# Attention tail and final layer norm: last unit's denominators summed on TensorE, base normalisation moved from VectorE to GpSimd

A Trainium2 kernel in raw Bass, reviewed for correctness before it was run.

## The reference

~~~python
import numpy as np
import jax
import jax.numpy as jnp
def _softmax(x, axis=-1):
    return jax.nn.softmax(x, axis=axis)
def _gelu(x):
    return jax.nn.gelu(x, approximate=True)
def _silu(x):
    return jax.nn.silu(x)
def _sigmoid(x):
    return jax.nn.sigmoid(x)
def _layernorm(x, axis=-1, eps=1e-05):
    m = jnp.mean(x, axis=axis, keepdims=True)
    v = jnp.var(x, axis=axis, keepdims=True)
    return (x - m) / jnp.sqrt(v + eps)
def _scatter_add(tgt, idx, src, axis=0):
    return tgt.at[idx].add(src)
def _segment_sum(src, seg, n):
    return jax.ops.segment_sum(src, seg, n)
kernel_name = 'mk_prb_d1_jaxref_r8_8176f8'
def setup_inputs(seed: int=0):
    np.random.seed(seed)
    _w = jnp.asarray
    def _L0_attn_setup():
        import jax, jax.numpy as jnp
        import numpy as np
        B, S, D, H, DH = (4, 256, 128, 16, 64)
        SCALE = 1.0 / DH ** 0.5
        LN_EPS = 1e-05
        def _layer_norm(x, gamma, beta):
            mu = jnp.mean(x, axis=-1, keepdims=True)
            var = jnp.mean(jnp.square(x - mu), axis=-1, keepdims=True)
            return gamma * (x - mu) * jax.lax.rsqrt(var + LN_EPS) + beta
        key = jax.random.key(seed)
        ks = jax.random.split(key, 5)
        h = jax.random.normal(ks[0], (B, S, D), dtype=jnp.float32)
        Wq = SCALE * jax.random.normal(ks[1], (D, H * DH), dtype=jnp.float32)
        Wk = SCALE * jax.random.normal(ks[2], (D, H * DH), dtype=jnp.float32)
        Wv = SCALE * jax.random.normal(ks[3], (D, H * DH), dtype=jnp.float32)
        Wo = SCALE * jax.random.normal(ks[4], (H * DH, D), dtype=jnp.float32)
        gamma = jnp.ones((D,), dtype=jnp.float32)
        beta = jnp.zeros((D,), dtype=jnp.float32)
        return {'h': h, 'Wq': Wq, 'Wk': Wk, 'Wv': Wv, 'Wo': Wo, 'gamma': gamma, 'beta': beta}
    _L0_attn_in = _L0_attn_setup()
    def _L0_ffn_setup():
        import jax, jax.numpy as jnp
        import numpy as np
        D_MODEL, D_FF, N_EXPERTS, TOP_K = (128, 256, 8, 2)
        B, S = (2, 256)
        key = jax.random.key(seed)
        ks = jax.random.split(key, 6)
        sd = 1.0 / np.sqrt(D_MODEL)
        sf = 1.0 / np.sqrt(D_FF)
        return {'x': jax.random.normal(ks[0], (B, S, D_MODEL), jnp.float32), 'router_w': jax.random.normal(ks[1], (N_EXPERTS, D_MODEL), jnp.float32) * sd, 'gate_w': jax.random.normal(ks[2], (N_EXPERTS, D_MODEL, D_FF), jnp.float32) * sd, 'gate_b': jnp.zeros((N_EXPERTS, D_FF), jnp.float32), 'up_w': jax.random.normal(ks[3], (N_EXPERTS, D_MODEL, D_FF), jnp.float32) * sd, 'up_b': jnp.zeros((N_EXPERTS, D_FF), jnp.float32), 'down_w': jax.random.normal(ks[4], (N_EXPERTS, D_FF, D_MODEL), jnp.float32) * sf, 'down_b': jnp.zeros((N_EXPERTS, D_MODEL), jnp.float32)}
    _L0_ffn_in = _L0_ffn_setup()
    _d = {'L0_attn_h': _L0_attn_in['h'], 'L0_attn_Wq': _L0_attn_in['Wq'], 'L0_attn_Wk': _L0_attn_in['Wk'], 'L0_attn_Wv': _L0_attn_in['Wv'], 'L0_attn_Wo': _L0_attn_in['Wo'], 'L0_attn_gamma': _L0_attn_in['gamma'], 'L0_attn_beta': _L0_attn_in['beta'], 'L0_ffn_router_w': _L0_ffn_in['router_w'], 'L0_ffn_gate_w': _L0_ffn_in['gate_w'], 'L0_ffn_gate_b': _L0_ffn_in['gate_b'], 'L0_ffn_up_w': _L0_ffn_in['up_w'], 'L0_ffn_up_b': _L0_ffn_in['up_b'], 'L0_ffn_down_w': _L0_ffn_in['down_w'], 'L0_ffn_down_b': _L0_ffn_in['down_b']}
    _x0 = _d['L0_attn_h']
    _d['L0_attn_h'] = jax.random.normal(jax.random.fold_in(jax.random.key(seed), 1), (4, 512, 128), dtype=_x0.dtype)
    del _x0
    return _d
def reference(L0_attn_h, L0_attn_Wq, L0_attn_Wk, L0_attn_Wv, L0_attn_Wo, L0_attn_gamma, L0_attn_beta, L0_ffn_router_w, L0_ffn_gate_w, L0_ffn_gate_b, L0_ffn_up_w, L0_ffn_up_b, L0_ffn_down_w, L0_ffn_down_b):
    def _L0_attn_ref(h, Wq, Wk, Wv, Wo, gamma, beta):
        import jax, jax.numpy as jnp
        import numpy as np
        B, S, D, H, DH = (4, 256, 128, 16, 64)
        SCALE = 1.0 / DH ** 0.5
        LN_EPS = 1e-05
        def _layer_norm(x, gamma, beta):
            mu = jnp.mean(x, axis=-1, keepdims=True)
            var = jnp.mean(jnp.square(x - mu), axis=-1, keepdims=True)
            return gamma * (x - mu) * jax.lax.rsqrt(var + LN_EPS) + beta
        b, s, d = h.shape
        q = (h @ Wq).reshape(b, s, H, DH)
        k = (h @ Wk).reshape(b, s, H, DH)
        v = (h @ Wv).reshape(b, s, H, DH)
        scores = jnp.einsum('bind,bjnd->bijn', q, k) * SCALE
        probs = jax.nn.softmax(scores, axis=2)
        attn_vec = jnp.einsum('bijn,bjnd->bind', probs, v).reshape(b, s, H * DH)
        attn_out = attn_vec @ Wo
        return _layer_norm(h + attn_out, gamma, beta)
    def _L0_ffn_ref(x, router_w, gate_w, gate_b, up_w, up_b, down_w, down_b):
        import jax, jax.numpy as jnp
        import numpy as np
        D_MODEL, D_FF, N_EXPERTS, TOP_K = (128, 256, 8, 2)
        B, S = (2, 256)
        b, s, d = x.shape
        xf = x.reshape(b * s, d)
        n = xf.shape[0]
        router_logits = xf @ router_w.T
        probs = jax.nn.softmax(router_logits, axis=-1)
        topv, topi = jax.lax.top_k(probs, TOP_K)
        mask = jnp.zeros_like(probs).at[jnp.arange(n)[:, None], topi].set(1.0)
        probs = probs * mask
        probs = probs / (probs.sum(axis=-1, keepdims=True) + 1e-09)
        g = jnp.einsum('nd,edf->nef', xf, gate_w) + gate_b
        u = jnp.einsum('nd,edf->nef', xf, up_w) + up_b
        h = jax.nn.silu(g) * u
        expert_out = jnp.einsum('nef,efd->ned', h, down_w) + down_b
        y = jnp.einsum('ne,ned->nd', probs, expert_out)
        return y.reshape(b, s, d)
    x = L0_attn_h
    xn = _layernorm(x, axis=-1)
    x = x + _L0_attn_ref(xn, L0_attn_Wq, L0_attn_Wk, L0_attn_Wv, L0_attn_Wo, L0_attn_gamma, L0_attn_beta) + _L0_ffn_ref(xn, L0_ffn_router_w, L0_ffn_gate_w, L0_ffn_gate_b, L0_ffn_up_w, L0_ffn_up_b, L0_ffn_down_w, L0_ffn_down_b)
    return x
_drawn_inputs = setup_inputs
def setup_inputs(seed=0):
    import zlib
    import numpy as np
    out = dict(_drawn_inputs(seed))
    spreads = {'L0_attn_gamma': (1.0, 0.2),
     'L0_attn_beta': (0.0, 0.1),
     'L0_ffn_gate_b': (0.0, 0.339),
     'L0_ffn_up_b': (0.0, 0.336),
     'L0_ffn_down_b': (0.0, 0.1)}
    factors = {}
    for name, (base, spread) in spreads.items():
        noise = np.random.default_rng([zlib.crc32(name.encode()), seed]).standard_normal(out[name].shape)
        drawn = base * np.exp(spread * noise) if base else spread * noise
        out[name] = jnp.asarray(drawn.astype(out[name].dtype))
    for name, factor in factors.items():
        out[name] = (out[name] * factor).astype(out[name].dtype)
    return out
~~~

## The kernel before

This version passed the check below.

Parts that the change does not touch are left out, as marked.

~~~python
from contextlib import ExitStack
import concourse.bass as bass
from concourse import mybir
ALU = mybir.AluOpType
ACT = mybir.ActivationFunctionType
AX = mybir.AxisListType
F32 = mybir.dt.float32
F32R = mybir.dt.float32r
P = 128
B, S, D = 4, 512, 128
T = B * S
NT = T // P
TB = S // P
DH = 64
NP = 8
E = 8
F = 256
NF = F // P
EPS = 1e-5
SCALE = DH ** -0.5
def layer_kernel(nc: bass.Bass, x, wq, wk, wv, wo, gamma, beta, router_w,
                 gate_w, gate_b, up_w, up_b, down_w, down_b, out):
    xr = x.rearrange("b (t p) d -> p (b t) d", p=P)
    outr = out.rearrange("b (t p) d -> p (b t) d", p=P)
    with ExitStack() as ctx:
        def sb(name, shape, dt=F32):
            return ctx.enter_context(nc.sbuf_tensor(name, shape, dt))
        def sem(name):
            return ctx.enter_context(nc.semaphore(name))
# ... lines 30 to 91 left out
        psum = ctx.enter_context(nc.psum_tensor("psum", [P, 8, 512], F32))
# ... lines 93 to 141 left out
        scores_ready = sem("scores_ready")
        probs_ready = sem("probs_ready")
        v_copied = [sem(f"v_copied{par}") for par in range(2)]
        part_sums = sem("part_sums")
        sums_ready = sem("sums_ready")
        pv_done = sem("pv_done")
        den_ready = sem("den_ready")
        log_ready = sem("log_ready")
        guess_ready = sem("guess_ready")
        inv_ready = sem("inv_ready")
        o_ready = sem("o_ready")
        wo_ready = sem("wo_ready")
        share_copied = sem("share_copied")
        added = sem("added")
        w_loaded = [sem(f"w_loaded{par}") for par in range(2)]
        w_parted = sem("w_parted")
        bias_set = sem("bias_set")
        gate_ready = sem("gate_ready")
        silu_ready = sem("silu_ready")
        hid_ready = sem("hid_ready")
        down_ready = sem("down_ready")
        y_added = sem("y_added")
        base_step = sem("base_step")
        base_var = sem("base_var")
        base_root = sem("base_root")
        normed = sem("normed")
        scaled = sem("scaled")
        out_ready = sem("out_ready")
        stored = sem("stored")
        LAST = NP * B - 1
        def after(pair, b, n):
            return not isinstance(pair, int) or 4 * pair + b >= n
        def walk(eng, unit, hooks=None):
            for b in range(B):
                unit(0, b, 2)
            with eng.Fori(1, NP - 1) as pair:
                for b in range(B):
                    unit(pair, b, 2)
            for b in range(B):
                if hooks and b in hooks:
                    unit(NP - 1, b, min(2, B - 1 - b), hooks[b])
                else:
                    unit(NP - 1, b, min(2, B - 1 - b))
        def following(pair, b, by=1):
            return (pair, b + by) if b + by < B else (pair + 1, b + by - B)
        def preceding(pair, b, by=1):
            return (pair, b - by) if b >= by else (pair - 1, b - by + B)
        block = ctx.enter_context(nc.Block())
        @block.tensor
        def _(pe):
            def turn(b):
                if b >= 2:
                    pe.wait_ge(xt_lo_ready, b - 1)
                for k in range(TB):
                    pe.wait_ge(xn_ready, TB * b + k + 1)
                    mm = pe.transpose(psum[:, turn_bank + b % 2, P * k:P * k + P], xn[:, TB * b + k, :], ident[:, :])
                mm.then_inc(xt_turned, 1)
            def turn_rows():
                pe.wait_ge(rows_loaded, 96)
# ... lines 201 to 203 left out
                for a in range(2):
                    mm = pe.matmul(psum[:, mx_bank, 128 + D * a:128 + D * a + D], ones[0:1, :], grow[:, a, :],
                                   start=True, stop=True)
                mm.then_inc(rows_turned, 1)
            def project_v(tiles):
                for t in tiles:
# ... lines 210 to 212 left out
                    for half in range(2):
# ... lines 214 to 217 left out
                        mm = pe.matmul(bank, xt_lo[:, tok], wv_hi[:, cols], start=False, stop=True)
                    mm.then_inc(v_ready, 1)
            def route_logits():
                pe.wait_ge(xt_copied, B)
                pe.wait_ge(xt_lo_ready, B)
                for t in range(NT):
                    mm = pe.matmul(psum[:, turn_bank, E * t:E * t + E], xt[:, P * t:P * t + P], rwt,
                                   start=True, stop=True)
                mm.then_inc(logits_ready, 1)
            def turn_prob(b):
                if b:
                    pe.wait_ge(probt_kept, b)
                for k in range(TB):
                    mm = pe.transpose(psum[0:E, turn_bank, P * k:P * k + P], prob[:, TB * b + k, :], ident[:, :])
                mm.then_inc(probt_turned, 1)
            def routed_bias(b):
                pe.wait_ge(probt_kept, b + 1)
                if b:
                    pe.wait_ge(bias_kept, b)
                for k in range(TB):
                    mm = pe.matmul(psum[:, turn_bank + 1, P * k:P * k + P], probt[:, P * k:P * k + P],
                                   down_bias[:, :], start=True, stop=True)
                mm.then_inc(bias_ready, 1)
            def project(pair, b):
                u, tok = 4 * pair + b, slice(S * b, S * b + S)
# ... lines 243 to 252 left out
            def scores_for_max(pair, b, js):
                u, par = 4 * pair + b, b % 2
                for j in js:
# ... lines 256 to 258 left out
                    if j >= 2:
                        pe.wait_ge(top_ready, 8 * u + j - 1)
                    pe.matmul(psum[:, mx_bank + j % 2, :], q_stack[0:DH, par, h, P * qt:P * qt + P],
                              k_ones[0:DH, par, h, :], start=True, stop=True).then_inc(top_scores, 1)
            def turn_max(pair, b):
                u, par = 4 * pair + b, b % 2
                pe.wait_ge(top_ready, 8 * u + 8)
                pe.transpose(turned, q_top[:, par, :], ident[:, :]).then_inc(top_turned, 1)
            def scores_stacked(u, par, kt):
                for h in range(2):
                    pe.matmul(psum[:, sc_bank + 2 * (kt % 2) + h, :], k_stack[:, par, h, P * kt:P * kt + P],
                              q_stack[:, par, h, :], start=True, stop=False)
            def scores_rest(u, par, kt):
                for h in range(2):
                    mm = pe.matmul(psum[:, sc_bank + 2 * (kt % 2) + h, :], k_ones[:, par, h, P * kt:P * kt + P],
                                   q_max[:, par, h, :], start=False, stop=True)
                mm.then_inc(scores_ready, 1)
            def values(u, par, kt):
                for h in range(2):
                    mm = pe.matmul(o_psum[DH * h:DH * h + DH, :], v_pair[:, par, kt, DH * h:DH * h + DH],
                                   probs[:, par, kt, h, :], start=(kt == 0), stop=(kt == TB - 1))
                if kt == TB - 1:
                    mm.then_inc(pv_done, 1)
            def denominators(u, u_par):
                pe.wait_ge(sums_ready, u + 1)
                for h in range(2):
                    mm = pe.matmul(den_psum[DH * h:DH * h + DH, :], ones[:, 0:DH], psums[:, u_par, h, :],
                                   start=True, stop=True)
                mm.then_inc(den_ready, 1)
            def output_share(pair, b):
                u, par = 4 * pair + b, b % 2
                pe.wait_ge(o_ready, u + 1)
                for t in range(TB):
                    mm = pe.matmul(o_psum[:, P * t:P * t + P], o_norm[:, P * t:P * t + P],
                                   wo_sb[:, pair, :], start=True, stop=True)
                mm.then_inc(wo_ready, 1)
            def unit(pair, b, left):
                u, par = 4 * pair + b, b % 2
                pe.wait_ge(copied[par], 16 * (u - par) + 32)
                scores_stacked(u, par, 0)
                scores_stacked(u, par, 1)
                pe.wait_ge(max_rows, 32 * u + 32)
                scores_rest(u, par, 0)
                scores_rest(u, par, 1)
                if after(pair, b, 1):
                    pe.wait_ge(o_copied, u)
                if after(pair, b, 2):
                    output_share(*preceding(pair, b, 2))
                if left:
                    scores_for_max(*following(pair, b), range(0, 2))
                if after(pair, b, 1):
                    denominators(u - 1, 1 - par)
                if left:
                    scores_for_max(*following(pair, b), range(2, 3))
                pe.wait_ge(probs_ready, 4 * u + 1)
                scores_stacked(u, par, 2)
                scores_rest(u, par, 2)
                if left:
                    scores_for_max(*following(pair, b), range(3, 5))
                pe.wait_ge(probs_ready, 4 * u + 2)
                scores_stacked(u, par, 3)
                scores_rest(u, par, 3)
# ... lines 321 to 328 left out
                values(u, par, 1)
                pe.wait_ge(probs_ready, 4 * u + 3)
                values(u, par, 2)
                if left:
                    turn_max(*following(pair, b))
                pe.wait_ge(probs_ready, 4 * u + 4)
                values(u, par, 3)
                if left > 1:
                    project(*following(pair, b, 2))
            def gate_up(e, par, blk, c, first):
# ... lines 339 to 342 left out
                for which in range(2):
# ... lines 344 to 346 left out
                    mm = pe.matmul(o, w_hi[par][:, which, f], xt_lo[:, tok], start=False, stop=True)
                mm.then_inc(gate_ready, 1)
            def down(e, par, blk, first):
                n = 4 * e + blk
# ... lines 351 to 353 left out
                for t in range(TB):
                    for c in range(NF):
                        mm = pe.matmul(psum[:, down_bank + blk % 2, P * t:P * t + P],
                                       hid[blk % 2][:, c, P * t:P * t + P], wd[par][:, c, :],
                                       start=(c == 0), stop=(c == NF - 1))
                mm.then_inc(down_ready, 1)
            def expert(e, par, first):
                pe.wait_ge(w_parted, 2 * e + 2)
                for blk in range(B):
                    for c in range(NF):
                        gate_up(e, par, blk, c, first)
                    if blk:
                        down(e, par, blk - 1, first)
                    elif not first:
                        down(e - 1, 1 - par, B - 1, False)
            pe.wait_ge(const_made, 3)
            turn(0)
            turn_rows()
            turn(1)
            pe.wait_ge(wv_split, 1)
            project_v(range(0, 4))
            turn(2)
            pe.wait_ge(rows_kept, 3)
            project(0, 0)
            project_v(range(4, 6))
            turn(3)
            project_v(range(6, 8))
            route_logits()
            scores_for_max(0, 0, range(0, 2))
            for j in range(2, 2 * TB):
                project_v(range(6 + j, 7 + j))
                scores_for_max(0, 0, range(j, j + 1))
            project_v(range(14, 15))
            turn_max(0, 0)
            project_v(range(15, 16))
            project(0, 1)
            pe.wait_ge(prob_ready, 1)
            pe.wait_ge(v_kept, NT)
            walk(pe, unit)
            pe.wait_ge(w_parted, 2)
            gate_up(0, 0, 0, 0, True)
            gate_up(0, 0, 0, 1, True)
            pe.wait_ge(o_copied, LAST + 1)
            output_share(NP - 1, B - 2)
            pe.wait_ge(inv_ready, 2 * LAST)
            denominators(LAST, 1)
            gate_up(0, 0, 1, 0, True)
            gate_up(0, 0, 1, 1, True)
            pe.wait_ge(share_copied, LAST)
            output_share(NP - 1, B - 1)
            down(0, 0, 0, True)
            for blk in range(2, B):
                for c in range(NF):
                    gate_up(0, 0, blk, c, True)
                down(0, 0, blk - 1, True)
            pe.wait_ge(w_parted, 4)
            pe.wait_ge(share_copied, LAST + 1)
            pe.wait_ge(inv_ready, 2 * LAST + 2)
            for blk in range(B):
                for c in range(NF):
                    gate_up(1, 1, blk, c, False)
                turn_prob(blk)
                down(*((1, 1, blk - 1) if blk else (0, 0, B - 1)), False)
                routed_bias(blk)
            with pe.Fori(1, E // 2) as twice:
                for par in range(2):
                    expert(2 * twice + par, par, False)
            down(E - 1, 1, B - 1, False)
        @block.scalar
        def _(act):
            def root(b):
                act.wait_ge(var_ready, b + 1)
                act.activation(small[:, 1, TB * b:TB * b + TB], small[:, 0, TB * b:TB * b + TB], ACT.Sqrt)\
                   .then_inc(root_ready, 1)
            def copy_xt(b):
# ... lines 429 to 449 left out
            def copy_output(u, par):
                act.wait_ge(pv_done, u + 1)
                act.activation(o_raw[:, par, :], o_psum, ACT.Copy).then_inc(o_copied, 1)
            def guess_inverse(u):
                act.wait_ge(den_ready, u + 1)
                act.activation(guess[:, :], den_psum, ACT.Ln).then_inc(log_ready, 1)
                act.wait_ge(log_ready, u + 1)
                act.activation(guess[:, :], guess[:, :], ACT.Exp, scale=-1.0).then_inc(guess_ready, 1)
# ... lines 458 to 462 left out
            def exponent(u, par, kt):
                act.wait_ge(scores_ready, 4 * u + kt + 1)
                act.activation(probs[:, par, kt, :, :], psum[:, sc_bank + 2 * (kt % 2):sc_bank + 2 * (kt % 2) + 2, :],
                               ACT.Exp, scale=SCALE).then_inc(probs_ready, 1)
            def unit(pair, b, left):
                u, par = 4 * pair + b, b % 2
                if after(pair, b, 2):
                    act.wait_ge(sums_ready, u - 1)
                exponent(u, par, 0)
                exponent(u, par, 1)
# ... lines 473 to 498 left out
            act.dma_start(router_rows, router_w).then_inc(rows_loaded, 16)
            act.dma_start(grow[:, 0, :], gamma.rearrange("(a n) -> a n", a=1)).then_inc(rows_loaded, 16)
            act.dma_start(grow[:, 1, :], beta.rearrange("(a n) -> a n", a=1)).then_inc(rows_loaded, 16)
            act.dma_start(down_bias[:, :], down_b).then_inc(rows_loaded, 16)
            root(0)
            root(1)
            act.wait_ge(wv_loaded, 16)
            act.activation(wv_hi, wv_in, ACT.Copy).then_inc(wv_rounded, 1)
            copy_xt(0)
            root(2)
            copy_xt(1)
            root(3)
            keep_v(range(0, 4))
            copy_xt(2)
            upper(0, 0)
            keep_v(range(4, 6))
            copy_xt(3)
            act.preload_act_table_set("natural_log_exp_and_others")
            keep_v(range(6, 8))
            act.wait_ge(shifted, 1)
            act.activation(prob[:, :, :], logit, ACT.Exp).then_inc(exp_ready, 1)
            keep_v(range(8, NT))
            upper(0, 1)
            walk(act, unit)
            copy_share(LAST - 1, False)
            guess_inverse(LAST)
            act.wait_ge(bias_set, 1)
            for blk in range(B):
                for c in range(NF):
                    gate(0, 0, blk, c)
                if blk == 1:
                    copy_share(LAST, False)
            act.wait_ge(bias_set, 2)
            for blk in range(B):
                for c in range(NF):
                    gate(1, 1, blk, c)
                act.wait_ge(probt_turned, blk + 1)
                if blk:
                    act.wait_ge(bias_ready, blk)
                act.activation(probt, psum[0:E, turn_bank, :], ACT.Copy).then_inc(probt_kept, 1)
                if blk == 2:
                    act.wait_ge(base_var, 1)
                    act.activation(small[:, 1, :], small[:, 0, :], ACT.Sqrt).then_inc(base_root, 1)
            with act.Fori(1, E // 2) as twice:
                for par in range(2):
                    expert(2 * twice + par, par)
        @block.vector
        def _(dve):
            step = 0
            def variances(b):
# ... lines 549 to 558 left out
                g = slice(TB * b, TB * b + TB)
                dve.tensor_scalar(small[:, 0, g], mv[:, g, 1], EPS, None, ALU.add).then_inc(var_ready, 1)
            def norm(b):
                nonlocal step
                dve.wait_ge(root_ready, b + 1)
                step = reciprocal_root(dve, small, slice(TB * b, TB * b + TB), stat_step, step)
                for t in range(TB * b, TB * b + TB):
                    dve.tensor_scalar(xn[:, t, :], rest[:, t, :], mv[:, t, 0:1], small[:, 2, t:t + 1],
                                      ALU.subtract, ALU.mult).then_inc(xn_ready, 1)
            def lower_xt(b):
                dve.wait_ge(xt_hi_ready, b + 1)
                dve.wait_ge(xt_copied, b + 1)
                dve.tensor_tensor(xt_lo[:, S * b:S * b + S], psum[:, turn_bank + b % 2, :],
                                  xt_hi[:, S * b:S * b + S].bitcast(F32), ALU.subtract).then_inc(xt_lo_ready, 1)
            def keep_rows():
                dve.wait_ge(rows_turned, 1)
# ... lines 575 to 579 left out
            def route_shift():
                dve.tensor_reduce(small[:, 4, :], logit, AX.X, ALU.max).then_inc(route_step, 1)
                dve.wait_ge(route_step, 1)
                top = small[:, 4, :].unsqueeze(2).to_broadcast([P, NT, E])
                dve.tensor_tensor(logit, logit, top, ALU.subtract).then_inc(shifted, 1)
            inv = small[:, 6, :].unsqueeze(2).to_broadcast([P, NT, E])
            def route_softmax():
                dve.wait_ge(exp_ready, 1)
                dve.tensor_reduce(small[:, 5, :], prob[:, :, :], AX.X, ALU.add).then_inc(route_step, 1)
                dve.wait_ge(route_step, 2)
                dve.reciprocal(small[:, 6, :], small[:, 5, :]).then_inc(route_step, 1)
                dve.wait_ge(route_step, 3)
                dve.tensor_tensor(prob[:, :, :], prob[:, :, :], inv, ALU.mult).then_inc(route_step, 1)
            def route_compare(ks):
                dve.wait_ge(route_step, 4)
# ... lines 595 to 601 left out
            def route_rank():
                dve.wait_ge(route_step, compared)
                dve.tensor_reduce(rank, above, AX.X, ALU.add).then_inc(route_step, 1)
            def route_weights():
                dve.wait_ge(route_step, compared + 1)
                dve.scalar_tensor_tensor(out=prob[:, :, :], in0=rank, scalar=2.0, in1=prob[:, :, :],
                                         op0=ALU.is_lt, op1=ALU.mult).then_inc(route_step, 1)
                dve.wait_ge(route_step, compared + 2)
                dve.tensor_reduce(small[:, 5, :], prob[:, :, :], AX.X, ALU.add).then_inc(route_step, 1)
                dve.wait_ge(route_step, compared + 3)
                dve.tensor_scalar(small[:, 5, :], small[:, 5, :], 1e-9, None, ALU.add).then_inc(route_step, 1)
                dve.wait_ge(route_step, compared + 4)
                dve.reciprocal(small[:, 6, :], small[:, 5, :]).then_inc(route_step, 1)
                dve.wait_ge(route_step, compared + 5)
                dve.tensor_tensor(prob[:, :, :], prob[:, :, :], inv, ALU.mult).then_inc(prob_ready, 1)
            def add_routed_bias(b):
                dve.wait_ge(bias_ready, b + 1)
                dve.wait_ge(y_added, TB * b + TB)
                part = rest[:, TB * b:TB * b + TB, :].rearrange("p t d -> p (t d)")
                dve.tensor_tensor(part, psum[:, turn_bank + 1, :], part, ALU.add).then_inc(bias_kept, 1)
            def lower(pair, b):
                u, par = 4 * pair + b, b % 2
                for h in range(2):
                    dve.wait_ge(hi_ready, 4 * u + h + 1)
                    dve.tensor_tensor(k_stack[DH:P, par, h, :], psum[DH * h:DH * h + DH, k_bank, :],
                                      k_ones[0:DH, par, h, :].bitcast(F32), ALU.subtract).then_inc(lo_ready, 1)
                for h in range(2):
                    dve.wait_ge(hi_ready, 4 * u + h + 3)
                    dve.tensor_tensor(q_max[0:DH, par, h, :], psum[DH * h:DH * h + DH, q_bank, :],
                                      q_stack[0:DH, par, h, :].bitcast(F32), ALU.subtract).then_inc(lo_ready, 1)
            def maxima(pair, b, js):
                u, par = 4 * pair + b, b % 2
# ... lines 634 to 637 left out
            def negate(pair, b):
                u, par = 4 * pair + b, b % 2
                dve.wait_ge(top_turned, u + 1)
                dve.tensor_scalar(neg[:, par, 0, :], turned, -1.0, None, ALU.mult).then_inc(neg_ready, 1)
                dve.wait_ge(neg_ready, 2 * u + 1)
                dve.scalar_tensor_tensor(out=neg[:, par, 1, :], in0=turned, scalar=-1.0,
                                         in1=neg[:, par, 0, :].bitcast(F32), op0=ALU.mult, op1=ALU.subtract)\
                   .then_inc(neg_ready, 1)
            def invert(u):
                dve.wait_ge(guess_ready, u + 1)
                dve.tensor_tensor(inv_den[:, :], den_psum, guess[:, :], ALU.mult).then_inc(inv_ready, 1)
                dve.wait_ge(inv_ready, 2 * u + 1)
                dve.scalar_tensor_tensor(out=inv_den[:, :], in0=inv_den[:, :], scalar=2.0, in1=guess[:, :],
                                         op0=ALU.subtract, op1=ALU.mult).then_inc(inv_ready, 1)
            def split_weights(pair, u):
                dve.wait_ge(qk_ready, 2 * u + 2)
# ... lines 654 to 656 left out
                dve.tensor_tensor(wqk_lo[:, :, :], src, wqk_hi[:, :, :].bitcast(F32), ALU.subtract)\
                   .then_inc(w_split, 1)
            def unit(pair, b, left):
                u = 4 * pair + b
                if left:
# ... lines 662 to 683 left out
            def add_expert(e, blk, first=False):
# ... lines 685 to 688 left out
                for k in range(TB):
# ... lines 690 to 692 left out
                    dve.scalar_tensor_tensor(out=rest[:, t, :], in0=psum[:, down_bank + blk % 2, P * k:P * k + P],
                                             scalar=prob[:, t, bass.ds(e, 1)], in1=rest[:, t, :],
                                             op0=ALU.mult, op1=ALU.add).then_inc(y_added, 1)
            def expert(e, par, between=None):
                set_bias(e, par)
# ... lines 698 to 706 left out
            def base_variances(b, done):
                g = slice(TB * b, TB * b + TB)
                dve.wait_ge(added, LAST - 2 + b)
                for t in range(TB * b, TB * b + TB):
                    dve.bn_stats(stats2[:, t, :], xn[:, t, :]).then_inc(base_step, 1)
                dve.wait_ge(base_step, done + TB)
                for t in range(TB * b, TB * b + TB):
                    dve.bn_aggr(mv2[:, t, :], stats2[:, t, :]).then_inc(base_step, 1)
                dve.wait_ge(base_step, done + 2 * TB)
                return done + 2 * TB
            dve.memset(k_ones[DH:DH + 2, :, :, :].rearrange("r a h s -> r (a h s)").bitcast(F32), 1.0)\
# ... lines 718 to 737 left out
            dve.wait_ge(logits_ready, 1)
            dve.tensor_copy(logit.rearrange("p t e -> p (t e)"), psum[:, turn_bank, 0:NT * E]).then_inc(logits_kept, 1)
            dve.wait_ge(logits_kept, 1)
            route_shift()
# ... lines 742 to 752 left out
            dve.wait_ge(ones_set, 1)
            negate(0, 0)
            lower(0, 1)
            walk(dve, unit)
            set_bias(0, 0)
            invert(LAST)
            done = 0
            for blk in range(B):
                for c in range(NF):
                    multiply(0, 0, blk, c)
                if blk:
                    add_expert(0, blk - 1, True)
                if blk >= 2:
                    done = base_variances(blk - 2, done)
            def between(blk):
                nonlocal done
                add_routed_bias(blk)
                if blk < 2:
                    done = base_variances(blk + 2, done)
                if blk == 1:
                    dve.tensor_scalar(small[:, 0, :], mv2[:, :, 1], EPS, None, ALU.add).then_inc(base_var, 1)
                if blk == 3:
                    dve.wait_ge(base_root, 1)
                    done = reciprocal_root(dve, small, slice(0, NT), base_step, done)
                    for t in range(NT):
                        dve.tensor_scalar(xn[:, t, :], xn[:, t, :], mv2[:, t, 0:1], small[:, 2, t:t + 1],
                                          ALU.subtract, ALU.mult).then_inc(normed, 1)
            expert(1, 1, between)
            with dve.Fori(1, E // 2) as twice:
                for par in range(2):
                    expert(2 * twice + par, par)
            add_expert(E - 1, B - 1)
            dve.wait_ge(scaled, 2)
            for b in range(B):
                g = slice(TB * b, TB * b + TB)
                dve.wait_ge(y_added, 4 * (4 * (E - 1) + b) + TB)
                dve.tensor_tensor(xn[:, g, :], xn[:, g, :], rest[:, g, :], ALU.add).then_inc(out_ready, 1)
        @block.gpsimd
        def _(pool):
            def normalise(u, par):
                pool.wait_ge(o_copied, u + 1)
                pool.wait_ge(inv_ready, 2 * u + 2)
                pool.tensor_tensor(o_norm[:, :], o_raw[:, par, :], inv_den[:, :], ALU.mult).then_inc(o_ready, 1)
            def add_share(u, b, first):
                pool.wait_ge(share_copied, u + 1)
                if not first:
                    pool.wait_ge(added, u)
                total = xn[:, TB * b:TB * b + TB, :].rearrange("p t d -> p (t d)")
                pool.tensor_tensor(total, total, share[:, :], ALU.subtract).then_inc(added, 1)
            def unit(pair, b, left, hook=None):
                u, par = 4 * pair + b, b % 2
                if hook:
                    hook()
                if after(pair, b, 2):
                    add_share(u - 2, (b + 2) % B, not after(pair, b, 3))
                pool.wait_ge(probs_ready, 4 * u + 2)
                if after(pair, b, 1):
                    pool.wait_ge(sums_ready, u)
                pool.tensor_tensor(psums[:, par, :, :], probs[:, par, 0, :, :], probs[:, par, 1, :, :], ALU.add)\
                    .then_inc(part_sums, 1)
                if not left:
                    normalise(u - 1, 1 - par)
                pool.wait_ge(probs_ready, 4 * u + 4)
                pool.tensor_tensor(psums[:, 2, :, :], probs[:, par, 2, :, :], probs[:, par, 3, :, :], ALU.add)\
                    .then_inc(part_sums, 1)
                pool.wait_ge(part_sums, 2 * u + 2)
                pool.tensor_tensor(psums[:, par, :, :], psums[:, par, :, :], psums[:, 2, :, :], ALU.add)\
                    .then_inc(sums_ready, 1)
                if left and after(pair, b, 1):
                    normalise(u - 1, 1 - par)
            def split(twice, par, first):
                e = 2 * twice + par
                pool.wait_ge(w_loaded[par], 48 * twice + 48)
                if not first:
                    pool.wait_ge(gate_ready, 8 * e - 8)
                pool.tensor_tensor(w_hi[par], w_in[par], ones[:, 0:1].unsqueeze(2).to_broadcast([P, 2, F]), ALU.mult)\
                    .then_inc(w_parted, 1)
                pool.wait_ge(w_parted, 2 * e + 1)
                pool.tensor_tensor(w_lo[par], w_in[par], w_hi[par].bitcast(F32), ALU.subtract).then_inc(w_parted, 1)
            def split_first():
                pool.wait_ge(scores_ready, 4 * LAST)
                split(0, 0, True)
            pool.memset(ident[:, :], 0.0).then_inc(const_made, 1)
            pool.memset(ones[:, :], 1.0).then_inc(const_made, 1)
            pool.wait_ge(const_made, 2)
            pool.affine_select(out=ident[:, :], in_=ident[:, :], compare_op=ALU.not_equal, fill=1.0,
                               base=0, pattern=[[-1, P]], channel_multiplier=1).then_inc(const_made, 1)
            pool.wait_ge(wv_rounded, 1)
            pool.tensor_tensor(wv_lo, wv_in, wv_hi.bitcast(F32), ALU.subtract).then_inc(wv_split, 1)
            walk(pool, unit, {B - 1: split_first})
            add_share(LAST - 1, B - 2, False)
            normalise(LAST, 1)
            add_share(LAST, B - 1, False)
            split(0, 1, True)
            with pool.Fori(1, E // 2) as twice:
                for par in range(2):
                    split(twice, par, False)
            pool.wait_ge(normed, NT)
            for a, op in ((0, ALU.mult), (1, ALU.add)):
                if a:
                    pool.wait_ge(scaled, 1)
                pool.tensor_tensor(xn[:, :, :], xn[:, :, :], gb[:, a:a + 1, :].to_broadcast([P, NT, D]), op)\
                    .then_inc(scaled, 1)
        @block.sync
        def _(sp):
            def move_max(pair, b):
                u, par = 4 * pair + b, b % 2
                for part in range(2):
                    sp.wait_ge(neg_ready, 2 * u + part + 1)
                    row = q_max[DH + part:DH + part + 1, par, :, :].rearrange("r h (t q) -> r (h t) q", q=P)
                    sp.dma_start(row.bitcast(F32), neg[:, par, part, :].bitcast(F32)).then_inc(max_rows, 16)
            def copy_upper(pair, b):
                u, par = 4 * pair + b, b % 2
                sp.wait_ge(hi_ready, 4 * u + 2)
                sp.dma_start(k_stack[0:DH, par, :, :].bitcast(F32), k_ones[0:DH, par, :, :].bitcast(F32))\
                  .then_inc(copied[par], 16)
                sp.wait_ge(hi_ready, 4 * u + 4)
                sp.dma_start(q_stack[DH:P, par, :, :].bitcast(F32), q_stack[0:DH, par, :, :].bitcast(F32))\
                  .then_inc(copied[par], 16)
            def copy_v(pair, b):
                sp.dma_start(v_pair[:, b % 2, :, :], v_all[:, TB * b:TB * b + TB, bass.ds(pair * P, P)])\
                  .then_inc(v_copied[b % 2], 16)
            def unit(pair, b, left, hook=None):
                if left and after(pair, b, 1):
                    sp.wait_ge(pv_done, 4 * pair + b)
                    copy_v(*following(pair, b))
                if left:
                    move_max(*following(pair, b))
                if left > 1:
                    copy_upper(*following(pair, b, 2))
                if hook:
# ... lines 884 to 891 left out
            def load_first():
                sp.wait_ge(v_copied[0], 8 * (LAST - 5) + 16)
                sp.wait_ge(v_copied[1], 8 * (LAST - 5) + 16)
                load_expert(0, 0)
                load_expert(1, 1)
# ... lines 897 to 908 left out
            copy_upper(0, 1)
            sp.wait_ge(v_kept, NT)
            walk(sp, unit, {0: load_first})
            with sp.Fori(1, E // 2) as twice:
# ... lines 913 to 917 left out
            for b in range(B):
                sp.wait_ge(out_ready, b + 1)
                sp.dma_start(outr[:, TB * b:TB * b + TB, :], xn[:, TB * b:TB * b + TB, :]).then_inc(stored, 16)
            sp.wait_ge(stored, 16 * B)
def reciprocal_root(dve, small, g, stat_step, step):
    dve.reciprocal(small[:, 2, g], small[:, 1, g]).then_inc(stat_step, 1)
    dve.wait_ge(stat_step, step + 1)
    dve.tensor_tensor(small[:, 3, g], small[:, 2, g], small[:, 2, g], ALU.mult).then_inc(stat_step, 1)
    dve.wait_ge(stat_step, step + 2)
    dve.tensor_tensor(small[:, 3, g], small[:, 3, g], small[:, 0, g], ALU.mult).then_inc(stat_step, 1)
    dve.wait_ge(stat_step, step + 3)
    dve.tensor_scalar(small[:, 3, g], small[:, 3, g], -0.5, 1.5, ALU.mult, ALU.add).then_inc(stat_step, 1)
    dve.wait_ge(stat_step, step + 4)
    dve.tensor_tensor(small[:, 2, g], small[:, 2, g], small[:, 3, g], ALU.mult).then_inc(stat_step, 1)
    dve.wait_ge(stat_step, step + 5)
    return step + 5
_INS = ['L0_attn_h', 'L0_attn_Wq', 'L0_attn_Wk', 'L0_attn_Wv', 'L0_attn_Wo', 'L0_attn_gamma', 'L0_attn_beta',
        'L0_ffn_router_w', 'L0_ffn_gate_w', 'L0_ffn_gate_b', 'L0_ffn_up_w', 'L0_ffn_up_b', 'L0_ffn_down_w',
        'L0_ffn_down_b']
_OUTS = [((4, 512, 128), 'float32')]
def kernel(**inputs):
# ... lines 939 to 944 left out
    for name in _INS:
        a = _np.ascontiguousarray(inputs[name])
        arrays[f"in_{name}_dram"] = a
        args.append(nc.dram_tensor(f"in_{name}_dram", a.shape, _mybir.dt.from_np(a.dtype), kind="ExternalInput").ap())
    for i, (shape, dtype) in enumerate(_OUTS):
        dt = _mybir.dt.from_np(_np.dtype(dtype))
        args.append(nc.dram_tensor(f"out_{i}_dram", shape, dt, kind="ExternalOutput").ap())
# ... lines 952 to 956 left out
~~~

## The change

The change shortens the hand-over from the attention walk to the expert phase. For the last unit, GpSimd adds only the first two probability tiles. TensorE takes that partial sum and the other two tiles in a three-matmul accumulation, right after the walk, so the reciprocal chain can start earlier. The final layer norm's mean subtraction and scaling move from sixteen VectorE instructions to two GpSimd ones, ahead of the existing gamma and beta steps.

~~~diff
--- before.py
+++ after.py
@@ -164,9 +164,8 @@
         base_step = sem("base_step")
         base_var = sem("base_var")
         base_root = sem("base_root")
         normed = sem("normed")
-        scaled = sem("scaled")
         out_ready = sem("out_ready")
         stored = sem("stored")
         LAST = NP * B - 1
         def after(pair, b, n):
@@ -283,8 +282,16 @@
                 pe.wait_ge(sums_ready, u + 1)
                 for h in range(2):
                     mm = pe.matmul(den_psum[DH * h:DH * h + DH, :], ones[:, 0:DH], psums[:, u_par, h, :],
                                    start=True, stop=True)
+                mm.then_inc(den_ready, 1)
+            def last_denominators():
+                pe.wait_ge(part_sums, 2 * LAST + 1)
+                for h in range(2):
+                    parts = (psums[:, 1, h, :], probs[:, 1, 2, h, :], probs[:, 1, 3, h, :])
+                    for i, part in enumerate(parts):
+                        mm = pe.matmul(den_psum[DH * h:DH * h + DH, :], ones[:, 0:DH], part,
+                                       start=(i == 0), stop=(i == len(parts) - 1))
                 mm.then_inc(den_ready, 1)
             def output_share(pair, b):
                 u, par = 4 * pair + b, b % 2
                 pe.wait_ge(o_ready, u + 1)
@@ -389,15 +396,15 @@
             project(0, 1)
             pe.wait_ge(prob_ready, 1)
             pe.wait_ge(v_kept, NT)
             walk(pe, unit)
+            pe.wait_ge(inv_ready, 2 * LAST)
+            last_denominators()
             pe.wait_ge(w_parted, 2)
             gate_up(0, 0, 0, 0, True)
             gate_up(0, 0, 0, 1, True)
             pe.wait_ge(o_copied, LAST + 1)
             output_share(NP - 1, B - 2)
-            pe.wait_ge(inv_ready, 2 * LAST)
-            denominators(LAST, 1)
             gate_up(0, 0, 1, 0, True)
             gate_up(0, 0, 1, 1, True)
             pe.wait_ge(share_copied, LAST)
             output_share(NP - 1, B - 1)
@@ -519,10 +526,10 @@
             act.activation(prob[:, :, :], logit, ACT.Exp).then_inc(exp_ready, 1)
             keep_v(range(8, NT))
             upper(0, 1)
             walk(act, unit)
+            guess_inverse(LAST)
             copy_share(LAST - 1, False)
-            guess_inverse(LAST)
             act.wait_ge(bias_set, 1)
             for blk in range(B):
                 for c in range(NF):
                     gate(0, 0, blk, c)
@@ -773,17 +780,14 @@
                     dve.tensor_scalar(small[:, 0, :], mv2[:, :, 1], EPS, None, ALU.add).then_inc(base_var, 1)
                 if blk == 3:
                     dve.wait_ge(base_root, 1)
                     done = reciprocal_root(dve, small, slice(0, NT), base_step, done)
-                    for t in range(NT):
-                        dve.tensor_scalar(xn[:, t, :], xn[:, t, :], mv2[:, t, 0:1], small[:, 2, t:t + 1],
-                                          ALU.subtract, ALU.mult).then_inc(normed, 1)
             expert(1, 1, between)
             with dve.Fori(1, E // 2) as twice:
                 for par in range(2):
                     expert(2 * twice + par, par)
             add_expert(E - 1, B - 1)
-            dve.wait_ge(scaled, 2)
+            dve.wait_ge(normed, 4)
             for b in range(B):
                 g = slice(TB * b, TB * b + TB)
                 dve.wait_ge(y_added, 4 * (4 * (E - 1) + b) + TB)
                 dve.tensor_tensor(xn[:, g, :], xn[:, g, :], rest[:, g, :], ALU.add).then_inc(out_ready, 1)
@@ -809,17 +813,16 @@
                 if after(pair, b, 1):
                     pool.wait_ge(sums_ready, u)
                 pool.tensor_tensor(psums[:, par, :, :], probs[:, par, 0, :, :], probs[:, par, 1, :, :], ALU.add)\
                     .then_inc(part_sums, 1)
-                if not left:
-                    normalise(u - 1, 1 - par)
-                pool.wait_ge(probs_ready, 4 * u + 4)
-                pool.tensor_tensor(psums[:, 2, :, :], probs[:, par, 2, :, :], probs[:, par, 3, :, :], ALU.add)\
-                    .then_inc(part_sums, 1)
-                pool.wait_ge(part_sums, 2 * u + 2)
-                pool.tensor_tensor(psums[:, par, :, :], psums[:, par, :, :], psums[:, 2, :, :], ALU.add)\
-                    .then_inc(sums_ready, 1)
-                if left and after(pair, b, 1):
+                if left:
+                    pool.wait_ge(probs_ready, 4 * u + 4)
+                    pool.tensor_tensor(psums[:, 2, :, :], probs[:, par, 2, :, :], probs[:, par, 3, :, :], ALU.add)\
+                        .then_inc(part_sums, 1)
+                    pool.wait_ge(part_sums, 2 * u + 2)
+                    pool.tensor_tensor(psums[:, par, :, :], psums[:, par, :, :], psums[:, 2, :, :], ALU.add)\
+                        .then_inc(sums_ready, 1)
+                if after(pair, b, 1):
                     normalise(u - 1, 1 - par)
             def split(twice, par, first):
                 e = 2 * twice + par
                 pool.wait_ge(w_loaded[par], 48 * twice + 48)
@@ -846,14 +849,14 @@
             split(0, 1, True)
             with pool.Fori(1, E // 2) as twice:
                 for par in range(2):
                     split(twice, par, False)
-            pool.wait_ge(normed, NT)
-            for a, op in ((0, ALU.mult), (1, ALU.add)):
-                if a:
-                    pool.wait_ge(scaled, 1)
-                pool.tensor_tensor(xn[:, :, :], xn[:, :, :], gb[:, a:a + 1, :].to_broadcast([P, NT, D]), op)\
-                    .then_inc(scaled, 1)
+            pool.wait_ge(base_step, 2 * NT + 5)
+            for n, (by, op) in enumerate(((mv2[:, :, 0:1], ALU.subtract), (small[:, 2, :].unsqueeze(2), ALU.mult),
+                                          (gb[:, 0:1, :], ALU.mult), (gb[:, 1:2, :], ALU.add))):
+                if n:
+                    pool.wait_ge(normed, n)
+                pool.tensor_tensor(xn[:, :, :], xn[:, :, :], by.to_broadcast([P, NT, D]), op).then_inc(normed, 1)
         @block.sync
         def _(sp):
             def move_max(pair, b):
                 u, par = 4 * pair + b, b % 2
~~~

## The check

The check is the build for the chip, then a run in the instruction-level simulator with its race detector on. The run must end, and the outputs must be finite and agree with the reference within bounds. The ways it can end:

A. it passes
B. a data race: two accesses to the same memory (SBUF, PSUM or DRAM) that nothing orders, a PSUM bank conflict among them
C. a semaphore race: a wait that different increments can meet, or an increment or clear that is not ordered with a wait and can change what the wait sees
D. deadlock or hang: instructions wait on each other for ever, whether the build finds the cycle, the simulator stops, or the run times out
E. NaN or inf turns up in an output or on the way
F. wrong values: finite, but they differ from the reference by more than the check allows
G. a read of memory that was never written or still holds another tile's data, or an access out of bounds
H. the build refuses the kernel: no space, an operand or instruction that the hardware rules do not allow, or a check of the builder such as low-precision accumulation
I. the chip stops the program with an error

## The review, before the run

**Semaphore counts.** Only unit LAST = 31 has `left == 0`.
- `part_sums` is 62 after unit 30, and the last unit's single add makes it 63 = `2 * LAST + 1`, which PE awaits.
- `sums_ready` now stops at 31. The visible waiters need no more: `denominators(LAST - 1)` waits for 31, ACT for `u - 1` = 30, and the pool in its last unit for 31.
- `den_ready` gets 31 increments in the walk and one from `last_denominators`, so 32 as `guess_inverse(LAST)` needs.
- `base_step` gets 16 `bn_stats`, 16 `bn_aggr` and 5 from `reciprocal_root`, which is 37 = `2 * NT + 5`.
- `normed` reaches 4, and DVE waits for 4.

**Final norm.** `base_step` 37 follows every `bn_stats` read of `xn` and the final write of `small[:, 2, :]`. Each `base_variances(b)` waits on `added`, up to `LAST + 1`, so the pool's earlier writes to `xn` are also covered. The four in-place steps are chained by `pool.wait_ge(normed, n)`. The broadcasts are `[P, NT, 1]` and `[P, 1, D]`, both valid. The arithmetic order is unchanged.

**Operands of `last_denominators`.** PE has already waited for `probs_ready, 4 * u + 4`, so `probs[:, 1, 2..3]` are complete. Tiles 0 and 1 come through `psums[:, 1]`. The two `h` groups write separate 64-partition halves, so per the Trainium skill's PSUM page `start` clears only each group's own quadrants. The dtypes of `ones` and `probs` are not visible. `probs` and `v_pair` are used without the `.bitcast(F32)` that the rounded tiles carry, so plain fp32 looks likely.

**`den_psum` and `guess` reuse.** `pe.wait_ge(inv_ready, 2 * LAST)` stands before the new matmuls, so both readers of unit 30's denominators and the reader of `guess` have finished.

**Deadlock.** `last_denominators` needs only the pool's first add and `invert(LAST - 1)`; both follow from work inside the walk. Putting `guess_inverse(LAST)` ahead of `copy_share(LAST - 1)` makes no cycle, because PE issues the denominators before that output share.

**`inv_den` reuse deserves the least trust.** There is one buffer, `inv_den[:, :]`. DVE writes it in `invert(u)` and the pool reads it in `normalise(u - 1)`. `invert` waits only on `guess_ready` and its own `inv_ready`; it never waits on `o_ready`.

In the steady loop the protection is indirect. PE runs `output_share(u - 1)`, with `pe.wait_ge(o_ready, u)`, before `denominators(u)`. So `den_ready`, `guess_ready` and then `invert(u)` all follow `normalise(u - 1)`. The old tail kept this order: `output_share(NP - 1, B - 2)` preceded `denominators(LAST, 1)`. It also had a second cover: the pool issued `normalise(LAST - 1)` before the additions that raised `sums_ready` to 32.

The new tail loses both covers:
- `last_denominators()` comes before `output_share(NP - 1, B - 2)`, so PE has not waited for `o_ready` 31.
- It waits for `part_sums` 63, which the pool raises before it issues `normalise(30, 0)`.
- `inv_ready` 62 only lets `normalise(30)` begin; it does not show that it has ended.
- ACT formerly reached `guess_inverse(LAST)` after `copy_share(LAST - 1)`, which follows unit 30's output share. That order is swapped too.

The chain is `part_sums` 63 and `inv_ready` 62 → `den_ready` 32 → `guess_ready` 32 → DVE's `inv_den = den * guess`. Nothing in it follows the pool's read `o_raw[:, par, :] * inv_den`. The pool's next signals, `o_ready` 31 and `added`, are consumed only later, among others by PE and by DVE's `base_variances`. `set_bias(0, 0)` runs before `invert(LAST)`; its body is not shown, but it has no evident reason to wait for `normalise`.

In time the pool probably finishes first, so the values may well be right. The accesses are still an unordered read on GpSimd and write on VectorE, which a race detector reports.

Chances: A 0.14, B 0.72, C 0.03, D 0.03, E 0.01, F 0.02, G 0.01, H 0.04, I 0.00.

Forecast: B

## The result

The version failed with a data race.

~~~text
RaceCondition: Single-core race (core 0)
WRITE(inv_den) without proper synchronization with prior op READ(inv_den) which is Pool instruction #166, but this WRITE is only synchronized with Pool instructions through #165.
Prior Instruction I-4021 :  PL TensorTensor wait:S[inv_ready]>=62 out=[dt.float32@o_norm_set:[[512, 128], [1, 512]]] in=[dt.float32@o_raw_set:[[1024, 128], [1, 512]], dt.float32@inv_den_set:[[512, 128], [1, 512]]] op=AluOpType.mult  update:S[o_ready]++1
Current Instruction I-3136 : DVE TensorTensor wait:S[guess_ready]>=32 out=[dt.float32@inv_den_set:[[512, 128], [1, 512]]] in=[dt.float32@psum_set+3584:[[4096, 128], [1, 512]], dt.float32@guess_set:[[512, 128], [1, 512]]] op=AluOpType.mult  update:S[inv_ready]++1
~~~

## The repair

A later version passed the same check. Against the failing version:

~~~diff
--- before.py
+++ after.py
@@ -756,18 +756,19 @@
             route_rank()
             maxima(0, 0, range(5, 6))
             route_weights()
             maxima(0, 0, range(6, 8))
             dve.wait_ge(ones_set, 1)
             negate(0, 0)
             lower(0, 1)
             walk(dve, unit)
             set_bias(0, 0)
+            dve.wait_ge(o_ready, LAST)
             invert(LAST)
             done = 0
             for blk in range(B):
                 for c in range(NF):
                     multiply(0, 0, blk, c)
                 if blk:
                     add_expert(0, blk - 1, True)
                 if blk >= 2:
                     done = base_variances(blk - 2, done)
~~~

## Why

The fault is an overwrite of `inv_den` on VectorE that is not ordered after GpSimd's read of the previous unit's value.

**The two accesses.** With `LAST = NP * B - 1` = 31, the tool's read waits for `inv_ready` 62. That is `pool.wait_ge(inv_ready, 2 * u + 2)` with u = 30, so it is `normalise(LAST - 1)` in the pool's last unit. The write waits for `guess_ready` 32, so it is the first instruction of `invert(LAST)`: `dve.tensor_tensor(inv_den[:, :], den_psum, guess[:, :], ALU.mult)`. There is one `inv_den` buffer for all units.

**What the write can know about the pool.** Going backwards from it:
- `guess_ready` 32 comes from the `Exp` in `guess_inverse(LAST)`, which follows `den_ready` 32.
- `den_ready` 32 comes from `last_denominators()`, which waits for `part_sums, 2 * LAST + 1` = 63.
- `part_sums` 63 comes from the add of probability tiles 0 and 1 in the pool's last unit.

In the changed pool `unit`, `if left:` skips the other additions in the last trip. `normalise(u - 1, 1 - par)` is therefore the next pool tensor operation after that add. This matches the message: the write is synchronised through Pool #165, and the read is #166. The match of #165 with that add is read off the code; the tool does not name #165.

The wait `pe.wait_ge(inv_ready, 2 * LAST)` does not help. It shows that unit 30's reciprocal has been written, which lets the read begin, not that the read has ended.

**How the earlier version was ordered.** PE ran `output_share(NP - 1, B - 2)`, with its wait for `o_ready` 31, before `denominators(LAST, 1)`. Also, `sums_ready` 32 was raised by pool additions that came after `normalise(LAST - 1)`. ACT moreover ran `copy_share(LAST - 1, False)` before `guess_inverse(LAST)`. The change took the last unit's denominators and guess out of these three orders.

**The repair.** It adds one line, `dve.wait_ge(o_ready, LAST)`, before `invert(LAST)`; the other printed lines are context. Each `normalise` adds one to `o_ready`, in unit order, so 31 is reached exactly when units 0 to 30 are done. The write now follows the completion of the very instruction that reads the old value.

This is a real ordering on the data, so it is a cure and not a silencing of the checker. It makes no cycle: `normalise(30)` needs `o_copied` 31 and `inv_ready` 62, both raised without `invert(LAST)`. The early matmuls, `Ln` and `Exp` keep their new place; the added wait holds VectorE's stream from `invert(LAST)` on.

**What is not settled.** The failing run stopped at the race, so it does not show whether its values would have been right. Because the repaired version differs from it in this one line and passes, the rest of the change is sound as far as the check sees. No timing of either version is shown.

## On a chip

It could do harm on a chip: the Trainium skill's architecture overview says that engines run in parallel and that unsynchronised access to the same memory is a real hazard, and in this code a late GpSimd read would multiply unit 30's `o_raw` by partly overwritten reciprocals. The matmuls and two activations between `part_sums` 63 and the write give the read some time, so it may often come out right; no chip run is shown.

## The review in hindsight

The review forecast the right letter and named the same pair of instructions as the tool. The deciding step was to treat `inv_den` as a single buffer and ask what orders `invert(u)` after `normalise(u - 1)`. It found that nothing in `invert` itself does so, and that the loop relied on PE's wait for `o_ready` ahead of `denominators`.

It then listed each cover that the new tail removes, and noted that `inv_ready` 62 lets the read begin but does not show its end. Its chain from `part_sums` 63 to the write fits the message's gap between Pool #165 and #166.

No real flaw shows. Its remark that the pool "probably finishes first" is a guess about timing that no run above supports, but the forecast did not rest on it.

## What to carry to other kernels

When a step in a loop's tail is moved earlier, list every reused tile that it and the steps after it overwrite, and find the wait that shows the previous trip's read has ended. That wait may sit on a third engine, as PE's `o_ready` wait did here, and vanish when two calls swap places. A semaphore that says a value is ready lets its reader start; reuse of the buffer must be ordered after the reader's completion, most plainly by a wait on the reader's own completion semaphore, counted to that trip.
